# Cross-attention with rotary embeddings followed by a top-two mixture-of-experts layer

A Trainium2 kernel in raw Bass, and a series of changes to it. Each change is traced through the code, then its result is given.

The kernel runs five engines side by side, each tracing its own unrolled sequence of steps from -8 to 72, and a second sequence for the expert slots. In the first, PE projects queries and keys into `bank_a` or `bank_b`, ScalarE's `swap` writes the rotated half into `turned`, VectorE forms `rc` and `rs`, and Pool (VectorE's `split` at -6 and -5) adds them and splits the sum into three bf16 `parts`. Those parts feed score matmuls, whose maxima VectorE reduces into `M` for the softmax. In the second, PE, ScalarE and VectorE compute each slot's expert product, Pool scatters `ys` into `results`, and `combine` adds the gated rows into `X`. Hand-placed semaphores such as `s_proj`, `s_turn`, `s_rope`, `s_p1` and `s_S`, counted per step or per head, order every hand-over between engines and every reuse of a buffer or bank.

## The inputs

The reference program's inputs, by name, type and shape:

~~~text
x: float32 [64, 64, 256]
ctx_2048: float32 [64, 64, 256]
L0_xattn_Wq: float32 [64, 64]
L0_xattn_bq: float32 [64]
L0_xattn_Wk: float32 [64, 64]
L0_xattn_bk: float32 [64]
L0_xattn_Wv: float32 [64, 64]
L0_xattn_bv: float32 [64]
L0_xattn_Wo: float32 [64, 64]
L0_xattn_bo: float32 [64]
L0_ffn_Wr: float32 [16, 256]
L0_ffn_bias: float32 [16]
L0_ffn_Wg: float32 [16, 256, 128]
L0_ffn_Wu: float32 [16, 256, 128]
L0_ffn_Wd: float32 [16, 128, 256]
L0_ffn_sWg: float32 [256, 128]
L0_ffn_sWu: float32 [256, 128]
L0_ffn_sWd: float32 [128, 256]
~~~

## The kernel

This version passes the check below. Parts that the changes do not touch are left out, as marked.

~~~python
import itertools
from contextlib import ExitStack
import concourse.bass as bass
from concourse import mybir
ALU = mybir.AluOpType
ACT = mybir.ActivationFunctionType
AX = mybir.AxisListType
F32 = mybir.dt.float32
BF16 = mybir.dt.bfloat16
I32 = mybir.dt.int32
class Step:
    def __init__(self, r, i=None, turn=4):
        self.r, self.i, self.turn = r, i, turn
    def batch(self, off=0):
        return self.r + off if self.i is None else self.turn * self.i + (self.r + off)
    def pair(self, off=0):
        h = (self.r + off) // 2
        return h if self.i is None else self.turn // 2 * self.i + h
    def mod(self, n, off=0):
        return (self.r + off) % n
    def odd_pair(self, off=0):
        return (self.r + off) // 2 % 2
    def value(self, per_batch, add):
        v = per_batch * self.r + add
        return v if self.i is None else (self.turn * per_batch) * self.i + v
    def pairs(self, off, per=1, add=0):
        v = per * ((self.r + off) // 2) + add
        return v if self.i is None else (self.turn // 2 * per) * self.i + v
    def turns(self, off, n, per, add=0):
        v = per * ((self.r + off) // n) + add
        return v if self.i is None else (self.turn // n * per) * self.i + v
    def has(self, off, n=64):
        return self.i is not None or 0 <= self.r + off < n
def wait(eng, sem, value, most=None):
    if isinstance(value, int):
        if most is not None:
            value = min(value, most)
        if value <= 0:
            return
    eng.wait_ge(sem, value)
def xattn_moe(nc, x, ctx_in, w6, bias6, rope, ident_in, w_router, b_router, w_gu, w_down,
              shared_gu, shared_down, counts, below, out):
    NB, C, T = 64, 64, 256
    P = 128
    H, D = 8, 8
    ORDER = (0, 2, 4, 6, 1, 3, 5, 7)
    NP = NB // 2
    PARTS = 3
    KR = PARTS * PARTS * D
    MROW = 96
    SCALE = float(D) ** -0.5
    EPS = 1e-5
    E, I = 16, 128
    TT = NP
    NS = 79
    SLOT_NUMBERS = 80
    ROW = T + 4
    BIG = 1024.0
    REGION = 4224
    BLANK = E * REGION
    RING = 12
    GROUP = 4
    SIZES = (4,) * 7 + (2, 2)
    GROUPS = len(SIZES)
    W = GROUP * E
    NC = GROUPS * E
    def first_of(g):
        return sum(SIZES[:g])
    def ranked(g, ops):
        return 1 + sum(16 + n for n in SIZES[:g]) + ops
    def placed(g, k):
        return ranked(g, 12 + SIZES[g] + 2 * k + 2)
    EARLY = 28
    SPOTS = ((64, 3), (64, 5), (64, 7), (65, 3), (65, 6), (66, 3), (67, 4), (68, 1), (68, 4), (68, 6), (69, 1), (69, 4),
             (69, 6), (70, 0), (70, 2), (70, 4), (70, 6), *((71, k) for k in range(8)), *((72, k) for k in range(6)))
    def slots_for(g):
        return (2 * P * first_of(g + 1) + E * (P - 1)) // P
    LATE_COPY = 28
    PLACED = [(8 * g + 17, 6) for g in range(6)] + [(62, 6), (66, 4), (69, 2)]
    slots = nc.dram_tensor("slots", (BLANK + P, ROW), F32, kind="Internal").ap()
    results = nc.dram_tensor("results", (2 * TT * P, T), F32, kind="Internal").ap()
    SLOTS = PARTS + 2 * PARTS - 1
    WIDE = 62
    scratch = nc.dram_tensor("parts", (NP, SLOTS, P, T), BF16, kind="Internal").ap()
    with ExitStack() as stack:
        def sb(name, shape, dt=F32):
            return stack.enter_context(nc.sbuf_tensor(name, shape, dt))
        def psum(name):
            return stack.enter_context(nc.psum_tensor(name, [P, 512], F32))
        def sem(name):
            return stack.enter_context(nc.semaphore(name))
        X = sb("X", [P, NP, T])
# ... lines 93 to 115 left out
        QK = sb("QK", [P, 8, H, T], BF16)
        Q = [QK[:, i] for i in range(4)]
        K = [QK[:, 4 + i] for i in range(4)]
        M = sb("M", [P, 2, 2 * H])
# ... lines 120 to 122 left out
        V = [wide[:, 1024 * i:1024 * i + 1024].rearrange("p (s b h e) -> p s b h e", s=2, b=2, h=H) for i in range(2)]
        Pr = [sb(f"Pr{i}", [P, 2 * T]) for i in range(H)]
        Vcols = [wide[:, 1024 * i:1024 * i + 1024] for i in range(2)]
        O = sb("O", [P, T])
        rden = sb("rden", [P, 16])
        On = [sb(f"On{i}", [P, 2, P]) for i in range(2)]
        OT = sb("OT", [P, T])
# ... lines 130 to 146 left out
        LG = sb("LG", [P, TT * E])
        route_sb = sb("route_sb", [P, 6, W])
        CU = sb("CU", [P, GROUPS + 1, W])
# ... lines 150 to 177 left out
        bank_a = psum("bank_a")
        bank_b = psum("bank_b")
        def bank_of_scores(r, k):
            return (bank_st + bank_s)[(H * (r - WIDE) + k) % 5] if r >= WIDE else bank_st[k % 2]
        tile_bank = (bank_a, bank_b)
        up_bank, mid_bank, down_bank = bank_st, (bank_o, bank_s[2]), bank_s[0:2]
        taken = [((n - 11) % 16 % 3, 1)[(n - 11) % 16 == 15] for n in range(2 * H)]
        S_BANK = (taken[:H], taken[H:])
        S_BACK = [[next(d for d in range(1, 9) if taken[H * m + k - d] == taken[H * m + k]) for k in range(H)]
                  for m in range(2)]
        s_x = [sem(f"s_xin{g}") for g in range(8)]
        s_w = sem("s_w")
        s_zero = sem("s_zero")
        s_pad = sem("s_pad")
        s_padc = sem("s_padc")
        s_wd = sem("s_wd")
# ... lines 194 to 210 left out
        s_vp = sem("s_vp")
        s_rope = sem("s_rope")
        s_dim = sem("s_dim")
        s_bias = sem("s_bias")
        s_wqk = sem("s_wqk")
        s_turn = sem("s_turn")
        s_qk = sem("s_qk")
        s_p1 = sem("s_p1")
        s_r1 = sem("s_r1")
        s_p2 = sem("s_p2")
        s_pt = sem("s_pt")
        s_S = sem("s_S")
        s_red = sem("s_red")
# ... lines 224 to 291 left out
        FIRST, LAST = -8, 73
        DRAIN = 64
        LOOP = None
        def steps(eng, step, first=FIRST, loop=LOOP, last=LAST, turn=4):
            for b in range(first, loop[0] if loop else last):
                step(Step(b, None, turn))
            if not loop:
                return
            with eng.Fori(loop[0] // turn, loop[1] // turn) as i:
                for r in range(turn):
                    step(Step(r, i, turn))
            for b in range(loop[1], last):
                step(Step(b, None, turn))
        def implied(eng, at, sem_, value):
            if at.r < 16 or at.r >= NS:
                wait(eng, sem_, value)
        SWAP_APART = 1
        LN1 = (0, 1, 2, 4, 8, 14, 20, 26, 32)
        BY_ROOT = 3
        SCALED = {1: 3, 5: 4, 7: 5, 9: 6, 11: 7}
        BATCHES, NORMED = {-3: (0, 1), -2: ()}, {-6: (0, 1), -4: ()}
        PAD = 64
        MINUS = -1.0058441162109375
        Qf, Kf = [q.bitcast(F32) for q in Q], [k.bitcast(F32) for k in K]
        STORES = {}
# ... lines 317 to 328 left out
        def held_by_stores(r):
            return sum(any(what == "store" for what, *_ in STORES[q]) for q in STORES if q <= r)
        def shared_tile(at, k):
            return SPOTS.index((at.r, k)) if (at.r, k) in SPOTS else -1
# ... lines 333 to 337 left out
        def apart(eng):
            eng.wait_ge(s_w, 32)
# ... lines 340 to 354 left out
            def load_x(g):
                sp.dma_start(X[:, 4 * g:4 * g + 4, :],
                             x.rearrange("(n p) t -> p n t", p=P)[:, 4 * g:4 * g + 4, :]).then_inc(s_x[g], 16)
# ... lines 358 to 366 left out
            def alone(sem_, value):
                wait(sp, sem_, known(value))
            def known(index):
                if not isinstance(index, int):
                    sp.compute_val(index)
                return index
# ... lines 373 to 401 left out
            def step(at):
                if at.r == -7:
                    sp.dma_start(X[:, 2:4, :], x.rearrange("(n p) t -> p n t", p=P)[:, 2:4, :]).then_inc(s_x[0], 16)
                    sp.dma_start(ident[:], ident_in).then_inc(s_ident, 16)
                    load_x(1)
                    load_x(2)
                if at.r in (2, 4):
                    route_tables(at.r)
                if at.r in (17, 21, 25, 29):
                    weights((at.r - 17) // 4)
                if at.i is None and at.r == 60:
                    late_weights()
                if at.i is None and at.r == DRAIN:
                    expert_weights()
                if at.r % 2 == 0 and at.has(8):
                    pair = known(at.pair(8))
                    alone(s_proj, at.value(1, 6))
                    load(ctx_k, s_ck, at, 8, pair)
                if at.r % 2 == 0 and at.has(4):
                    pair = known(at.pair(4))
                    alone(s_vp, at.pairs(4, add=-1))
                    load(ctx_v, s_cv, at, 4, pair)
                if at.i is None and at.r == -3:
                    sp.wait_ge(s_pad, 3)
                    sp.wait_ge(s_padc, 3)
                    sp.wait_ge(s_zero, 10)
                for batch in BATCHES.get(at.r, (at.r + 3,) if at.has(3) else ()):
                    c, pair = batch % 4, batch // 2
                    alone(s_ptw[2 * (pair % 2)], 16 * (pair // 2 + 1))
                    alone(s_ptw[2 * (pair % 2) + 1], 32 * (pair // 2 + 1))
                    alone(s_ST, H * (batch - 3))
                    read_parts(sp, Q[c], batch, 0)
                    if batch:
                        read_parts(sp, K[c], batch, 1)
                if at.has(1):
                    if at.r in STORES and at.r < DRAIN:
                        sp.wait_ge(s_stored, held_by_stores(at.r))
                    alone(s_tme, at.value(1, 2))
                    c = at.mod(4, 1)
                    m = at.mod(2, 1)
                    sp.dma_start(Q[c][MROW:MROW + 2].rearrange("r h t -> r (h t)"), Mt[:, m, :]).then_inc(s_mr[m], 16)
                if at.has(5):
                    pair = known(at.pair(5))
                    alone(s_pt, at.value(1, 6))
                    qk_ = at.mod(2, 5)
                    write_parts(sp, pair, qk_)
                    if qk_ and at.r != -4:
                        write_parts(sp, pair, qk_, 1)
                if at.r in (-3, -1, 1, 3, 5):
                    load_x(3 + (at.r + 3) // 2)
# ... lines 452 to 508 left out
        def _(pool):
# ... lines 510 to 562 left out
            def split_maxima(at):
                c = at.mod(2)
                wait(pool, s_red, at.value(8, 24))
                wait(pool, s_TM, at.value(1, 1))
                nc.gpsimd.tensor_tensor(Mb[:, c, 0, :], M[:, c, :], newton[:, 2:3].to_broadcast([P, 2 * H]),
                                        ALU.subtract).then_inc(s_hi, 1)
                wait(pool, s_hi, at.value(1, 3))
                nc.gpsimd.tensor_tensor(Mb[:, c, 1, :], M[:, c, :], Mb[:, c, 0, :],
                                        ALU.subtract).then_inc(s_msp, 1)
            def step(at):
                if at.r % 2 == 0 and at.has(-4):
                    p = at.odd_pair(-4)
                    y, t = vv[:, p, 3:4], newton[:, 0:1]
                    if at.pair(-4) % GROUP == 0:
                        wait(pool, s_second, 16 * (at.pair(-4) - RING + GROUP))
                    wait(pool, s_guess, at.pairs(-4, add=1))
                    nc.gpsimd.tensor_tensor(y, vv[:, p, 0:1], newton[:, 1:2], ALU.pow).then_inc(s_nw, 1)
                    wait(pool, s_nw, at.pairs(-4, 3, 1))
                    nc.gpsimd.tensor_tensor(t, mv2[:, p, 0:1], y, ALU.mult).then_inc(s_nw, 1)
                    wait(pool, s_nw, at.pairs(-4, 3, 2))
                    nc.gpsimd.tensor_tensor(vv[:, p, 0:1], newton[:, 2:3], t, ALU.subtract).then_inc(s_nw, 1)
                if at.r in SCALED:
                    scales(SCALED[at.r])
                for what, g, k, first, end in STORES.get(at.r, ()):
                    if what == "number":
                        number(g, k)
                    else:
                        scatter(g, k, first, end)
                if at.r in STORES and at.r < DRAIN:
                    nc.gpsimd.memset(stored, 0.0).then_inc(s_stored, 1)
                if at.r == -2:
                    split_maxima(at)
                if at.has(6) and at.r >= -4:
                    p, h = at.odd_pair(6), at.mod(2)
                    wait(pool, s_rope, at.value(1, 7))
                    wait(pool, s_pt, at.value(1, 5))
                    nc.gpsimd.tensor_tensor(qk[:, h], rc[:, h], rs[:, h], ALU.add).then_inc(s_qk, 1)
                    wait(pool, s_ptw[at.mod(4, 6)], at.turns(6, 4, 32 if h else 16))
                    nc.gpsimd.tensor_tensor(parts[:, p, h, 0, :], rc[:, h], rs[:, h], ALU.add).then_inc(s_p1, 1)
                    wait(pool, s_p1, at.value(1, 7))
                    nc.gpsimd.tensor_tensor(rest[:, h], qk[:, h], parts[:, p, h, 0, :], ALU.subtract).then_inc(s_r1, 1)
                if at.has(2) and at.r != -2:
                    split_maxima(at)
                if at.has(6) and at.r >= -4:
                    p, h = at.odd_pair(6), at.mod(2)
                    nc.gpsimd.tensor_tensor(parts[:, p, h, 1, :], qk[:, h], parts[:, p, h, 0, :],
                                            ALU.subtract).then_inc(s_p2, 1)
                    wait(pool, s_p2, at.value(1, 7))
                    wait(pool, s_r1, at.value(1, 7))
                    nc.gpsimd.tensor_tensor(parts[:, p, h, 2, :], rest[:, h], parts[:, p, h, 1, :],
                                            ALU.subtract).then_inc(s_pt, 1)
            steps(pool, step)
            for k in range(2):
                scatter(8, k, 30, 32)
            def put(at):
                if at.has(-4, NS):
                    wait(pool, s_ye, at.value(1, -3))
                    pool.indirect_dma_start(
                        out=results, out_offset=bass.IndirectOffsetOnAxis(
                            ap=ids_out[:, at.mod(8, -4):at.mod(8, -4) + 1], axis=0),
                        in_=ys[at.mod(8, -4)], in_offset=None,
                        bounds_check=2 * TT * P - 1, oob_is_err=False).then_inc(s_put[at.mod(8, -4)], 16)
            steps(pool, put, 0, None, NS + 4)
        @block.scalar
        def _(act):
            def root(n):
                first, end = LN1[n:n + 2]
                act.wait_ge(s_mv1, end)
                nc.scalar.activation(std1[:, first:end], mv1[:, first:end, 1], ACT.Sqrt, bias=eps[:, 0:1]).then_inc(s_std1, 1)
            def copy_pad(i):
                act.wait_ge(s_pad, 3)
                nc.scalar.activation(Kf[i][PAD:P], Kf[0][PAD:P], ACT.Copy).then_inc(s_padc, 1)
            def swap(at, half):
                bank = bank_a if at.r == -5 else bank_b
                wait(act, s_proj, at.value(1, 7))
                wait(act, s_rope, at.value(1, 6))
                nc.scalar.activation(turned[C * half:C * half + C], bank[C - C * half:P - C * half, 0:T],
                                     ACT.Copy).then_inc(s_turn, 1)
            for b in range(2):
                act.dma_start(by_dim[C * b:C * b + C],
                              ident_in.rearrange("(d b h) c -> b d (h c)", d=D, b=2)[b]).then_inc(s_dim, 16)
            root(0)
            def shared_silu(n):
                wait(act, s_sa, n - 1)
# ... lines 647 to 749 left out
        def _(dve):
# ... lines 751 to 755 left out
            def stats(first, end):
                for p in range(first, end + 1):
                    if p < end:
                        if p % 4 == 0 or p == first:
                            dve.wait_ge((s_x0, s_x1)[p] if p < 2 else s_x[p // 4], 16)
                        wait(dve, s_mv1, p - 1)
                        nc.vector.bn_stats(st1[:, p % 2, :], X[:, p, :]).then_inc(s_st1, 1)
                    if p > first:
                        dve.wait_ge(s_st1, p)
                        nc.vector.bn_aggr(mv1[:, p - 1, :], st1[:, (p - 1) % 2, :]).then_inc(s_mv1, 1)
            def scales(n):
# ... lines 767 to 770 left out
                nc.vector.scalar_tensor_tensor(shift1[:, first:end], mv1[:, first:end, 0], -1.0,
                                               rstd1[:, first:end], ALU.mult, ALU.mult).then_inc(s_rstd1, 1)
            stats(0, 1)
            scales(0)
# ... lines 775 to 780 left out
            for n in range(1, 3):
                nc.vector.memset(*pads[n]).then_inc(s_pad, 1)
            dve.wait_ge(s_w, 32)
            def split(h):
                first, second, third = (parts[:, 0, h, n, :] for n in range(3))
                dve.wait_ge(s_rope, h + 1)
                nc.vector.tensor_tensor(qk[:, h], rc[:, h], rs[:, h], ALU.add).then_inc(s_qk, 1)
                nc.vector.tensor_tensor(first, rc[:, h], rs[:, h], ALU.add).then_inc(s_p1, 1)
                dve.wait_ge(s_qk, h + 1)
                dve.wait_ge(s_p1, h + 1)
                nc.vector.tensor_tensor(second, qk[:, h], first, ALU.subtract).then_inc(s_p2, 1)
                nc.vector.tensor_tensor(rest[:, h], qk[:, h], first, ALU.subtract).then_inc(s_r1, 1)
                dve.wait_ge(s_p2, h + 1)
                dve.wait_ge(s_r1, h + 1)
                nc.vector.tensor_tensor(third, rest[:, h], second, ALU.subtract).then_inc(s_pt, 1)
            done = [ranked(GROUPS, 0)]
            def then(ins):
# ... lines 798 to 800 left out
            def by_expert(t):
                return t[:].rearrange("p (n e) -> p n e", e=E)
            def over_experts(v, n=TT):
                return v.rearrange("p (n o) -> p n o", o=1).to_broadcast([P, n, E])
            def numbers(size):
                return cnt[:, 0:E].rearrange("p (o e) -> p o e", o=1).to_broadcast([P, size, E])
            def by_group(v):
                return v.rearrange("p (g e) -> p g e", e=E)
            def in_groups(v):
                return v.rearrange("p (o e) -> p o e", o=1).to_broadcast([P, GROUPS, E])
# ... lines 811 to 861 left out
            DUE = {(60, 5): (6, range(0, 2)), (60, 7): (6, range(2, 4)), (61, 1): (6, range(4, 6)),
# ... lines 863 to 868 left out
            SPREAD = {(0, 6): (0,), (0, 7): (1,), (1, 0): (2,), (1, 1): (3,), (1, 6): (4,), (1, 7): (5,),
# ... lines 870 to 878 left out
            def shared_products(n, first, end):
                if first <= n - 1 < end:
                    j = n - 1
                    wait(dve, s_sd, j - 1)
                    wait(dve, s_ssi, j + 1)
                    nc.vector.tensor_tensor(aT[j % 2][:, 0:P], sg[:, j % 2, 0:I], up_bank[j % 2][:, I:2 * I],
                                            ALU.mult).then_inc(s_sa, 1)
                if first <= n - 3 < end:
                    j = n - 3
                    wait(dve, s_sd, j + 1)
                    nc.vector.tensor_tensor(X[:, j, :], X[:, j, :], down_bank[j % 2][:, 0:T],
                                            ALU.add).then_inc(s_sx, 1)
# ... lines 891 to 928 left out
            TABLES = {(69, 5): (0, 1, 2, 3), (69, 7): (4, 5, 6), (70, 1): (7, 8, 9), (70, 3): (10, 11, 12)}
            def variance(pair):
                wait(dve, s_mv2, pair + 1)
                nc.vector.tensor_scalar(vv[:, pair % 2, 0:1], mv2[:, pair % 2, 1:2], EPS, None, ALU.add).then_inc(s_guess, 1)
            STATS = {((p - 10) // 2, 4 * (p % 2) + 3): p for p in range(4, NP)}
            def step(at):
                for k in range(H):
                    if at.r % 2 == 1 and at.has(-3) and k == 3:
                        wait(dve, s_x2, at.pairs(-3, add=1))
                    if at.r % 2 == 1 and at.has(-3) and k == 4:
                        wait(dve, s_st2, at.pairs(-3, add=1))
                    if at.has(2):
                        c = at.mod(2)
                        wait(dve, s_S, at.value(8, 16 + k + 1))
                        if k == 0:
                            wait(dve, s_msp, at.value(1, 1))
                        nc.vector.tensor_reduce(M[:, c, 2 * ORDER[k]:2 * ORDER[k] + 2],
                                                bank_s[S_BANK[c][k]][:].rearrange("p (a s) -> p a s", a=2),
                                                AX.X, ALU.max).then_inc(s_red, 1)
                    if k == 2 and at.r % 2 == 1 and at.has(-3):
                        pair = at.pair(-3)
                        xp = X[:, bass.ds(pair, 1), :].rearrange("p a t -> p (a t)")
                        wait(dve, s_WO, at.pairs(-3, add=1))
                        nc.vector.scalar_tensor_tensor(xp, bank_b[:, 0:T], beff[:, 0:1], xp,
                                                       ALU.add, ALU.add).then_inc(s_x2, 1)
# ... lines 954 to 962 left out
                    if k == (3 if at.r == DRAIN else 2) and at.r % 2 == 0 and at.has(-6):
                        if at.i is None and at.r == 6:
                            dve.wait_ge(s_wr, 64)
                            constants()
                        wait(dve, s_lg, at.pairs(-6, add=1))
                        apart(dve)
                        nc.vector.tensor_tensor(LG[:, bass.ds(E * at.pair(-6), E)], bank_b[:, 0:E],
                                                br[:], ALU.add).then_inc(s_lge, 1)
                    if k == 5 and at.has(-1):
# ... lines 972 to 979 left out
                        if half == 0:
                            wait(dve, s_BT, at.pairs(-1, add=-1))
                        nc.vector.tensor_tensor(
                            On[at.odd_pair(-1)][:, :, C * half:C * half + C]
                            .rearrange("p a (j g e) -> p a j g e", g=2, e=D), o[:, :, :, :, 0:D],
                            rden[:].rearrange("p (a j g o) -> p a j g o", a=2, g=2, o=1)
                            .to_broadcast([P, 2, H // 2, 2, D]),
                            ALU.mult).then_inc(s_On, 1)
                    if k == 5 and at.has(6):
                        h = at.mod(2)
                        wait(dve, s_turn, at.value(2, 14))
                        wait(dve, s_p1, at.value(1, 5))
                        if at.r == -6:
                            dve.wait_ge(s_bias, 1)
                            nc.vector.tensor_copy(bias_qk[:], bank_o[:, 2:6]).then_inc(s_bias, 1)
                            dve.wait_ge(s_bias, 2)
                        bank = bank_a if at.r == -5 else bank_b
                        nc.vector.scalar_tensor_tensor(rc[:, h, :], bank[:, 0:T], bias_qk[:, 2 * h:2 * h + 1],
                                                       tab[:, 0, :], ALU.add, ALU.mult)
                        nc.vector.scalar_tensor_tensor(rs[:, h, :], turned[:], bias_qk[:, 2 * h + 1:2 * h + 2],
                                                       tab[:, 1, :], ALU.add, ALU.mult).then_inc(s_rope, 1)
                    if (at.r, k) in STATS:
                        stats(STATS[at.r, k], STATS[at.r, k] + 1)
                    n = shared_tile(at, k)
                    shared_products(n, 0, EARLY)
                    g, ops = due(at, k)
                    for n in ops:
# ... lines 1007 to 1012 left out
                    if (at.r, k) == (71, 1):
                        dve.wait_ge(s_PV, 2 * NB)
                        dve.wait_ge(s_BT, NP)
                        nc.vector.tensor_tensor(prob[:, 1, :], m1[:, 1, :], m1[:, 0, :], ALU.subtract)
                        nc.vector.tensor_tensor(by_expert(Lm), by_expert(LG), over_experts(m1[:, 0, :]),
                                                ALU.subtract).then_inc(s_ex, 1)
                if at.r in (-6, -5):
                    split(at.r + 6)
# ... lines 1021 to 1023 left out
                if at.r == -3:
                    dve.wait_ge(s_ident, 16)
                    nc.vector.tensor_copy(ident_b[:], ident[:]).then_inc(s_ident_b, 1)
                    dve.wait_ge(s_bo, 1)
                    nc.vector.tensor_tensor(beff[:], bank_o[:, 0:1], bias[:, 4:5], ALU.add).then_inc(s_beff, 1)
            steps(dve, step)
            def product(at, n, base):
                if at.has(-1, n):
                    implied(dve, at, s_h, at.value(1, base - 2))
                    wait(dve, s_si, at.value(1, base))
                    nc.vector.tensor_tensor(ar[at.mod(2, -1)][:], sg[:, at.mod(2, -1), 0:I],
                                            up_bank[at.mod(2, -1)][:, I:2 * I], ALU.mult).then_inc(s_a, 1)
            def slot_products(at):
                if at.r < 2:
                    dve.wait_ge(s_t, at.r + 1)
                    nc.vector.tensor_copy(xTs[at.r][:], tile_bank[at.r][:, 0:2 * P]
                                          .rearrange("p (c n) -> p c n", c=2)).then_inc(s_te, 1)
                product(at, NS, 0)
                if at.has(-1, NS):
                    wait(dve, s_put[at.mod(8, -1)], at.turns(-1, 8, 16))
                    nc.vector.tensor_copy(ids_out[:, at.mod(8, -1):at.mod(8, -1) + 1],
                                          xg[:, at.mod(8, -1), T:T + 1].bitcast(I32)).then_inc(s_idc, 1)
                if at.has(-4, NS):
                    wait(dve, s_d, at.value(1, -3))
                    implied(dve, at, s_put[at.mod(8, -4)], at.turns(-4, 8, 16))
                    nc.vector.tensor_copy(ys[at.mod(8, -4)], down_bank[at.mod(2)][:, 0:T]).then_inc(s_ye, 1)
            def gates(n):
                dve.wait_ge(s_ex, 3)
                if n == 0:
                    then(nc.vector.tensor_reduce(prob[:, 2, :], by_expert(Le), AX.X, ALU.add))
                if n == 1:
                    then(nc.vector.reciprocal(prob[:, 3, :], prob[:, 2, :]))
                if n == 2:
                    then(nc.vector.tensor_tensor(prob[:, 1, :], prob[:, 0, :], prob[:, 3, :], ALU.mult))
                if n == 3:
                    then(nc.vector.scalar_tensor_tensor(prob[:, 2, :], prob[:, 3, :], 1e-9, prob[:, 1, :], ALU.add, ALU.add))
                if n == 4:
                    then(nc.vector.reciprocal(prob[:, 0, :], prob[:, 2, :]))
                if n == 5:
                    nc.vector.tensor_tensor(gate[:, 0, :], prob[:, 3, :], prob[:, 0, :], ALU.mult)
                    then(nc.vector.tensor_tensor(gate[:, 1, :], prob[:, 1, :], prob[:, 0, :], ALU.mult))
            def combine(g, j):
                k, n = j // SIZES[g], j % SIZES[g]
                p = first_of(g) + n
                if j == 0:
                    dve.wait_ge(s_y[g % 3], 32 * (g // 3 + 1))
                    dve.wait_ge(s_sx, first_of(g + 1))
                if k == 1:
                    dve.wait_ge(s_hs, p + 1)
                nc.vector.scalar_tensor_tensor(X[:, p, :], pair_in[:, g % 3, k, n, :], gate[:, k, p:p + 1], X[:, p, :],
                                               ALU.mult, ALU.add).then_inc((s_hs, s_comb)[k], 1)
            def step_of_slots(at):
                slot_products(at)
                if 12 <= at.r < 18:
                    gates(at.r - 12)
                g, j = (at.r - 33) // 8, (at.r - 33) % 8
                if 0 <= g < 6:
                    combine(g, j)
                if at.r >= 80:
                    for j in range(2 * (at.r - 80), 2 * (at.r - 79)):
                        combine(6, j)
            steps(dve, step_of_slots, 0, None, NS + 4)
            dve.wait_ge(s_d, NS)
            for j in range(6, 8):
                combine(6, j)
            for n in range(EARLY + 1, TT + 3):
                shared_products(n, EARLY, TT)
            for g in range(7, GROUPS):
                for j in range(2 * SIZES[g]):
                    combine(g, j)
        @block.tensor
        def _(pe):
            pe.wait_ge(s_wd, 32)
            def held(at, bank, main):
                for sem_, value, most in ((main,) if at.i is not None else (main, *readers(at, bank))):
                    wait(pe, sem_, value, most)
            def readers(at, bank):
                even = at.r % 2 == 0
                if bank is bank_a:
                    return ((s_tme, at.value(1, 1), NB), (s_On, at.value(1, -1), NB),
                            (s_Ve, at.pairs(0 if even else 1, add=1), NP))
                last, norm = (-4, -8) if even else (-3, -7)
                return ((s_rope, at.value(1, 6), NB), (s_BTe, at.pairs(last, add=1), NP),
                        (s_x2, at.pairs(-4 if even else -5, add=1), NP),
                        (s_xte, at.pairs(norm if even else -7, add=1), NP), (s_lge, at.pairs(norm, add=1), NP))
            def shared_matmuls(n, first, end):
                if first <= n < end:
                    wait(pe, s_sa, n - 1)
                    wait(pe, s_xte, n + 1)
                    for u in range(2):
                        for c in range(2):
                            last = nc.tensor.matmul(up_bank[n % 2][:, I * u:I * u + I], sgu[:, c, I * u:I * u + I],
                                                    xT_all[:, n, c, :], start=(c == 0), stop=(c == 1))
                    last.then_inc(s_sg, 1)
                if first <= n - 2 < end:
                    j = n - 2
                    wait(pe, s_sa, j + 1)
                    wait(pe, s_sx, j - 1)
                    nc.tensor.matmul(down_bank[j % 2][:, 0:T], aT[j % 2][:, 0:P], sd[:],
                                     start=True, stop=True).then_inc(s_sd, 1)
            def values(at, group):
                off = -group
                wait(pe, s_exp, at.value(8, 8 * off + 4 * group + 4))
                if group == 0:
                    wait(pe, s_Ve, at.pairs(0, add=1))
                    wait(pe, s_Oe, at.value(1, 0))
                b = at.mod(2, off)
                for chunk in range(2):
                    for j in range(4):
                        first = 32 * (H * (2 * chunk + b) + 2 * j + group) - (D + 1) * group
                        last = nc.tensor.matmul(bank_o[32 * j:32 * j + 32, 0:T],
                                                Vcols[at.odd_pair(off)][:, first:first + 32],
                                                Pr[4 * group + j][:, T * chunk:T * chunk + T],
                                                start=(group == 0 and chunk == 0), stop=(group == 1 and chunk == 1))
                last.then_inc(s_PV, 1)
            def step(at):
                even = at.r % 2 == 0
                if at.r == -3:
                    pe.wait_ge(s_rope, 1)
                    nc.tensor.matmul(bank_o[:, 0:1], w[:, 5, :], bias[:, 5:6], start=True, stop=True).then_inc(s_bo, 1)
                if at.r == -2:
                    pe.wait_ge(s_rope, 2)
                if at.r == -1:
                    pe.wait_ge(s_ident_b, 1)
                if at.r == 0:
                    pe.wait_ge(s_beff, 1)
                for k in range(H):
                    if at.has(2):
                        c = at.mod(4, 2)
                        if k == 0:
                            v = 32 * ((at.r + 2) // 4 + 1)
                            wait(pe, s_stk[c], v if at.i is None else 32 * at.i + v)
                        wait(pe, s_red, at.value(8, 16 + k + 1 - S_BACK[at.mod(2)][k]))
                        for t in range(2):
                            last = nc.tensor.matmul(bank_s[S_BANK[at.mod(2)][k]][:, T * t:T * t + T],
                                                    Q[c][0:KR, ORDER[k], P * t:P * t + P], K[c][0:KR, ORDER[k], :],
                                                    start=True, stop=True)
                        last.then_inc(s_S, 1)
                    if k == 4 and at.has(6):
                        p = at.odd_pair(6)
                        if even:
                            wait(pe, s_xn, at.pairs(6, add=1))
                            held(at, bank_b, (s_lge, at.pairs(-6, add=1), NP))
                        else:
                            wait(pe, s_ck[p], at.turns(5, 4, 16, 16))
                            if at.r > -5:
                                held(at, bank_b, (s_x2, at.pairs(-3, add=1), NP))
# ... lines 1171 to 1174 left out
                        nc.tensor.matmul(bank[:, 0:T], w_qk[:, 0 if even else 1, :], source[:, p, :],
                                         start=True, stop=True).then_inc(s_proj, 1)
                        if at.r == -6:
                            pe.wait_ge(s_dim, 32)
                            pe.wait_ge(s_w, 32)
                            nc.tensor.matmul(bank_o[:, 2:6], by_dim[:], bias[:, 0:4],
                                             start=True, stop=True).then_inc(s_bias, 1)
                    if at.has(0):
                        c = at.mod(4)
                        if k == 0:
                            m = at.mod(2)
                            v = 16 * (at.r // 2 + 1)
                            wait(pe, s_mr[m], v if at.i is None else 32 * at.i + v)
                        wait(pe, s_exp, at.value(8, k - 4 if (at.r, k) >= (WIDE, 5) else k - 1 if (at.r, k) < (WIDE, 2) else 0))
                        if (at.r, k) == (WIDE, 2):
                            pe.wait_ge(s_red, H * NB)
                        for s in range(2):
                            last = nc.tensor.matmul(bank_of_scores(at.r, k)[:, T * s:T * s + T],
                                                    K[c][0:MROW + 2, ORDER[k], P * s:P * s + P],
                                                    Q[c][0:MROW + 2, ORDER[k], :], start=True, stop=True)
                        last.then_inc(s_ST, 1)
                    if not even and k == 1 and at.has(-3):
                        held(at, bank_b, (s_BTe, at.pairs(-3, add=1), NP))
                        nc.tensor.matmul(bank_b[:, 0:T], w[:, 5, :], OT[:], start=True, stop=True).then_inc(s_WO, 1)
                    if even and k == (3 if at.r == DRAIN else 2) and at.has(-6):
                        if at.i is None and at.r == 6:
                            pe.wait_ge(s_wr, 64)
                        held(at, bank_b, (s_xte, at.pairs(-6, add=1), NP))
# ... lines 1203 to 1208 left out
                        if (at.r - 1, 6) in PLACED:
                            wait(pe, s_rt, placed(PLACED.index((at.r - 1, 6)), 1) - 1)
                        held(at, bank_a, (s_On, at.value(1, -1), NB) if even else (s_Ve, at.pairs(1, add=1), NP))
                        nc.tensor.transpose(bank_a[:].bitcast(BF16)[0:4 * H, 0:P],
                                            Mb[:, at.mod(2, 1)].rearrange("p a h -> p (a h)"),
                                            ident_b[:]).then_inc(s_TM, 1)
                    if k == 2 and at.has(-1):
                        values(at, 1)
                    if k == 4 and at.has(-1):
                        wait(pe, s_Oe, at.value(1, 0))
                        held(at, bank_a, (s_tme, at.value(1, 2), NB))
                        if (at.r - 1, 6) in PLACED and not at.has(1):
                            wait(pe, s_rt, placed(PLACED.index((at.r - 1, 6)), 1) - 1)
                        for t in range(2):
                            last = nc.tensor.transpose(bank_a[:, P * t:P * t + P], O[:, P * t:P * t + P], ident[:])
                        last.then_inc(s_T1, 1)
                    if k == 6 and at.has(0):
                        values(at, 0)
                    if even and k == 6 and at.has(-2):
                        wait(pe, s_On, at.value(1, 0))
                        held(at, bank_b, (s_rope, at.value(1, 7), NB))
                        if at.i is None:
                            wait(pe, s_lge, at.pairs(-6, add=1))
                        for t in range(2):
                            last = nc.tensor.transpose(bank_b[:, P * t:P * t + P], On[at.odd_pair(-2)][:, t, :], ident[:])
                        last.then_inc(s_BT, 1)
                    if even and k == 7 and at.has(2):
                        p = at.odd_pair(2)
                        wait(pe, s_cv[p], at.turns(2, 4, 16, 16))
                        held(at, bank_a, (s_On, at.value(1, 0), NB))
                        if at.i is None:
                            wait(pe, s_tme, at.value(1, 2))
                        for s in range(2):
                            last = nc.tensor.matmul(bank_a[:, P * s:P * s + P], ctx_v[:, p, P * s:P * s + P],
                                                    w[:, 4, :], start=True, stop=True)
                        last.then_inc(s_vp, 1)
                    if not even and k == 7 and at.has(-5):
                        wait(pe, s_xs, at.pairs(-5, add=1))
                        held(at, bank_b, (s_rope, at.value(1, 7), NB))
                        if at.i is None:
                            wait(pe, s_x2, at.pairs(-3, add=1), NP)
                        for c in range(2):
                            last = nc.tensor.transpose(bank_b[:, P * c:P * c + P],
                                                       ring[:, at.pair(-5) % RING, P * c:P * c + P], ident[:])
                        last.then_inc(s_xt, 1)
                    g = PLACED.index((at.r, k)) if (at.r, k) in PLACED else -1
                    if g >= 0:
# ... lines 1256 to 1259 left out
                        nc.tensor.matmul(bank_a[:, 0:cols], low[:, 1, :], CU[:, g, 0:cols], start=False,
                                         stop=True).then_inc(s_pos, 1)
                        if g == GROUPS - 1:
                            nc.tensor.matmul(bank_a[:, 256 - NC:256], low[:, 1, :], CU[:, 1:GROUPS + 1, 0:E],
                                             start=True, stop=True).then_inc(s_carry, 1)
                    if (at.r, k) == (70, 5):
                        pe.wait_ge(s_tab, 13)
# ... lines 1267 to 1271 left out
                    if n == 0:
                        pe.wait_ge(s_late, 32)
                        pe.wait_ge(s_exp, H * NB)
                        pe.wait_ge(s_red, H * NB)
                    shared_matmuls(n, 0, EARLY)
            pe.wait_ge(s_zero, 7)
# ... lines 1278 to 1315 left out
            def slot_rows(at):
                wait(pe, s_xg[at.mod(8)], at.turns(0, 8, 16, 16))
                return xg[:, at.mod(8), :]
# ... lines 1319 to 1341 left out
def kernel(**inputs):
# ... lines 1343 to 1345 left out
    H, D, T = 8, 8, 256
    x = np.ascontiguousarray(np.asarray(inputs["x"]).reshape(4096, T))
    ctx = np.ascontiguousarray(np.asarray(inputs["ctx_2048"]).reshape(4096, T))
    def by_channel(a, turn=0):
        v = np.asarray(a).reshape(H, D, *np.asarray(a).shape[1:])
        return np.roll(v, -turn, axis=1).swapaxes(0, 1).reshape(np.asarray(a).shape)
# ... lines 1352 to 1357 left out
    ang = np.arange(T, dtype=np.float32)[None, :] * np.tile(freq, 2)[:, None]
    sign = np.where(np.arange(D) < D // 2, -1.0, 1.0).astype(np.float32)[:, None]
    one = np.stack([np.cos(ang), np.sin(ang) * sign], axis=1).astype(np.float32)
    rope = np.tile(np.repeat(one, H, axis=0), (2, 1, 1))
    arrays = {"x_dram": x, "ctx_dram": ctx, "w6": np.ascontiguousarray(w6),
              "bias6": np.ascontiguousarray(np.tile(b6, (2, 1))), "rope": np.ascontiguousarray(rope),
              "ident_dram": np.eye(128, dtype=np.float32)}
    m = {n: np.asarray(inputs["L0_ffn_" + n]) for n in ("Wr", "bias", "Wg", "Wu", "Wd", "sWg", "sWu", "sWd")}
    E, P = 16, 128
# ... lines 1367 to 1369 left out
    arrays |= {
        "w_router": np.ascontiguousarray(m["Wr"].T), "b_router": np.tile(m["bias"][None], (P, 1)),
        "w_gu": np.concatenate([m["Wg"], m["Wu"]], axis=2), "w_down": np.ascontiguousarray(m["Wd"]),
        "s_gu": np.concatenate([m["sWg"], m["sWu"]], axis=1), "s_down": np.ascontiguousarray(m["sWd"]),
        "counts": np.tile(counts, (P, 1)), "below": below,
    }
    nc = bacc.Bacc("TRN2", target_bir_lowering=False, num_devices=1)
    args = [nc.dram_tensor(n, a.shape, mybir.dt.from_np(a.dtype), kind="ExternalInput").ap() for n, a in arrays.items()]
    out = nc.dram_tensor("out", (4096, T), F32, kind="ExternalOutput").ap()
# ... lines 1379 to 1382 left out
~~~

## The check

Each version is built for the chip and then run in the instruction-level simulator with its race detector on. The run must end, and the outputs must be finite and agree with the reference within bounds. A version can fail by a data race (a PSUM bank conflict among them), a semaphore race, a deadlock, NaN or inf, wrong values, a read of memory that it has not written, or a refusal by the build. The simulator fills memory that was never written with NaN and refuses most reads of bytes that still belong to an earlier tile.

## Change 1, to the kernel above

~~~diff
--- before.py
+++ after.py
@@ -214,6 +214,7 @@
         s_bias = sem("s_bias")
         s_wqk = sem("s_wqk")
         s_turn = sem("s_turn")
+        s_rs = sem("s_rs")
         s_qk = sem("s_qk")
         s_p1 = sem("s_p1")
         s_r1 = sem("s_r1")
@@ -594,7 +595,11 @@
                     split_maxima(at)
                 if at.has(6) and at.r >= -4:
                     p, h = at.odd_pair(6), at.mod(2)
+                    wait(pool, s_turn, at.value(2, 14))
+                    wait(pool, s_p1, at.value(1, 5))
+                    nc.gpsimd.tensor_tensor(rs[:, h], turned[:], tab[:, 1, :], ALU.mult).then_inc(s_rs, 1)
                     wait(pool, s_rope, at.value(1, 7))
+                    wait(pool, s_rs, at.value(1, 7))
                     wait(pool, s_pt, at.value(1, 5))
                     nc.gpsimd.tensor_tensor(qk[:, h], rc[:, h], rs[:, h], ALU.add).then_inc(s_qk, 1)
                     wait(pool, s_ptw[at.mod(4, 6)], at.turns(6, 4, 32 if h else 16))
@@ -635,9 +640,13 @@
             def swap(at, half):
                 bank = bank_a if at.r == -5 else bank_b
                 wait(act, s_proj, at.value(1, 7))
-                wait(act, s_rope, at.value(1, 6))
-                nc.scalar.activation(turned[C * half:C * half + C], bank[C - C * half:P - C * half, 0:T],
-                                     ACT.Copy).then_inc(s_turn, 1)
+                wait(act, s_rs, at.value(1, 6))
+                if at.r == -6:
+                    act.wait_ge(s_bias, 2)
+                own = slice(C * half, C * half + C)
+                h = at.mod(2)
+                nc.scalar.activation(turned[own], bank[C - C * half:P - C * half, 0:T], ACT.Identity,
+                                     bias=bias_qk[own, 2 * h + 1:2 * h + 2]).then_inc(s_turn, 1)
             for b in range(2):
                 act.dma_start(by_dim[C * b:C * b + C],
                               ident_in.rearrange("(d b h) c -> b d (h c)", d=D, b=2)[b]).then_inc(s_dim, 16)
@@ -784,6 +793,7 @@
             def split(h):
                 first, second, third = (parts[:, 0, h, n, :] for n in range(3))
                 dve.wait_ge(s_rope, h + 1)
+                dve.wait_ge(s_rs, h + 1)
                 nc.vector.tensor_tensor(qk[:, h], rc[:, h], rs[:, h], ALU.add).then_inc(s_qk, 1)
                 nc.vector.tensor_tensor(first, rc[:, h], rs[:, h], ALU.add).then_inc(s_p1, 1)
                 dve.wait_ge(s_qk, h + 1)
@@ -987,17 +997,20 @@
                             ALU.mult).then_inc(s_On, 1)
                     if k == 5 and at.has(6):
                         h = at.mod(2)
-                        wait(dve, s_turn, at.value(2, 14))
+                        wait(dve, s_proj, at.value(1, 7))
                         wait(dve, s_p1, at.value(1, 5))
                         if at.r == -6:
                             dve.wait_ge(s_bias, 1)
                             nc.vector.tensor_copy(bias_qk[:], bank_o[:, 2:6]).then_inc(s_bias, 1)
                             dve.wait_ge(s_bias, 2)
+                        wait(dve, s_turn, at.value(2, 14))
+                        wait(dve, s_p1, at.value(1, 5))
                         bank = bank_a if at.r == -5 else bank_b
                         nc.vector.scalar_tensor_tensor(rc[:, h, :], bank[:, 0:T], bias_qk[:, 2 * h:2 * h + 1],
-                                                       tab[:, 0, :], ALU.add, ALU.mult)
-                        nc.vector.scalar_tensor_tensor(rs[:, h, :], turned[:], bias_qk[:, 2 * h + 1:2 * h + 2],
-                                                       tab[:, 1, :], ALU.add, ALU.mult).then_inc(s_rope, 1)
+                                                       tab[:, 0, :], ALU.add, ALU.mult).then_inc(s_rope, 1)
+                        if at.r < -4:
+                            wait(dve, s_turn, at.value(2, 14))
+                            nc.vector.tensor_tensor(rs[:, h, :], turned[:], tab[:, 1, :], ALU.mult).then_inc(s_rs, 1)
                     if (at.r, k) in STATS:
                         stats(STATS[at.r, k], STATS[at.r, k] + 1)
                     n = shared_tile(at, k)
@@ -1103,7 +1116,7 @@
                     return ((s_tme, at.value(1, 1), NB), (s_On, at.value(1, -1), NB),
                             (s_Ve, at.pairs(0 if even else 1, add=1), NP))
                 last, norm = (-4, -8) if even else (-3, -7)
-                return ((s_rope, at.value(1, 6), NB), (s_BTe, at.pairs(last, add=1), NP),
+                return ((s_rope, at.value(1, 6), NB), (s_turn, at.value(2, 12), 2 * NB), (s_BTe, at.pairs(last, add=1), NP),
                         (s_x2, at.pairs(-4 if even else -5, add=1), NP),
                         (s_xte, at.pairs(norm if even else -7, add=1), NP), (s_lge, at.pairs(norm, add=1), NP))
             def shared_matmuls(n, first, end):
@@ -1143,6 +1156,7 @@
                     nc.tensor.matmul(bank_o[:, 0:1], w[:, 5, :], bias[:, 5:6], start=True, stop=True).then_inc(s_bo, 1)
                 if at.r == -2:
                     pe.wait_ge(s_rope, 2)
+                    pe.wait_ge(s_turn, 4)
                 if at.r == -1:
                     pe.wait_ge(s_ident_b, 1)
                 if at.r == 0:
@@ -1227,6 +1241,7 @@
                     if even and k == 6 and at.has(-2):
                         wait(pe, s_On, at.value(1, 0))
                         held(at, bank_b, (s_rope, at.value(1, 7), NB))
+                        wait(pe, s_turn, at.value(2, 14), 2 * NB)
                         if at.i is None:
                             wait(pe, s_lge, at.pairs(-6, add=1))
                         for t in range(2):
@@ -1245,6 +1260,7 @@
                     if not even and k == 7 and at.has(-5):
                         wait(pe, s_xs, at.pairs(-5, add=1))
                         held(at, bank_b, (s_rope, at.value(1, 7), NB))
+                        wait(pe, s_turn, at.value(2, 14), 2 * NB)
                         if at.i is None:
                             wait(pe, s_x2, at.pairs(-3, add=1), NP)
                         for c in range(2):
~~~

The change adds the bias to `turned` on ScalarE, moves the product into `rs` to GpSimd from `at.r` of -4 on, and counts it with a new semaphore `s_rs`. Two things are to be checked: whether ScalarE and VectorE reads of `bank_a` and `bank_b` stay apart and finish before PE overwrites them, and whether `s_rs`, `s_turn` and `s_p1` order every write and read of `turned` and `rs`.

In `swap` ScalarE awaits `s_proj` of `at.r + 7`, reads both halves and adds 2 to `s_turn`. VectorE reads the bank for `rc` behind `wait(dve, s_turn, at.value(2, 14))`, which counts both halves, so the reads never overlap. At -6 VectorE copies `bias_qk` before that wait, so ScalarE's `act.wait_ge(s_bias, 2)` is met. PE refills `bank_b` behind both readers: `readers` asks `s_rope` for `at.r + 6` and `s_turn` for `2 * at.r + 12`, the previous step, and the transposes at `k` of 6 and 7 ask for this step. `bank_a`, read at -5, is guarded at -2 by counts of 2 and 4.

`s_rs` rises once a step, from VectorE at -6 and -5 and from Pool afterwards. `swap` awaits `at.r + 6`, so the previous product has read `turned`. Pool's product awaits both halves through `s_turn`, and `s_p1` of `at.r + 5`, the last add that read `rs[:, h]` two steps back. The adds await `s_rs` of `at.r + 7`, and `split` awaits `h + 1`.

Verdict: it passes the check.

Result: the version passed the check.

## Change 2, on top of change 1

~~~diff
--- before.py
+++ after.py
@@ -997,8 +997,6 @@
                             ALU.mult).then_inc(s_On, 1)
                     if k == 5 and at.has(6):
                         h = at.mod(2)
-                        wait(dve, s_proj, at.value(1, 7))
-                        wait(dve, s_p1, at.value(1, 5))
                         if at.r == -6:
                             dve.wait_ge(s_bias, 1)
                             nc.vector.tensor_copy(bias_qk[:], bank_o[:, 2:6]).then_inc(s_bias, 1)
@@ -1009,7 +1007,6 @@
                         nc.vector.scalar_tensor_tensor(rc[:, h, :], bank[:, 0:T], bias_qk[:, 2 * h:2 * h + 1],
                                                        tab[:, 0, :], ALU.add, ALU.mult).then_inc(s_rope, 1)
                         if at.r < -4:
-                            wait(dve, s_turn, at.value(2, 14))
                             nc.vector.tensor_tensor(rs[:, h, :], turned[:], tab[:, 1, :], ALU.mult).then_inc(s_rs, 1)
                     if (at.r, k) in STATS:
                         stats(STATS[at.r, k], STATS[at.r, k] + 1)
@@ -1116,7 +1113,7 @@
                     return ((s_tme, at.value(1, 1), NB), (s_On, at.value(1, -1), NB),
                             (s_Ve, at.pairs(0 if even else 1, add=1), NP))
                 last, norm = (-4, -8) if even else (-3, -7)
-                return ((s_rope, at.value(1, 6), NB), (s_turn, at.value(2, 12), 2 * NB), (s_BTe, at.pairs(last, add=1), NP),
+                return ((s_rope, at.value(1, 6), NB), (s_BTe, at.pairs(last, add=1), NP),
                         (s_x2, at.pairs(-4 if even else -5, add=1), NP),
                         (s_xte, at.pairs(norm if even else -7, add=1), NP), (s_lge, at.pairs(norm, add=1), NP))
             def shared_matmuls(n, first, end):
@@ -1156,7 +1153,6 @@
                     nc.tensor.matmul(bank_o[:, 0:1], w[:, 5, :], bias[:, 5:6], start=True, stop=True).then_inc(s_bo, 1)
                 if at.r == -2:
                     pe.wait_ge(s_rope, 2)
-                    pe.wait_ge(s_turn, 4)
                 if at.r == -1:
                     pe.wait_ge(s_ident_b, 1)
                 if at.r == 0:
@@ -1241,7 +1237,6 @@
                     if even and k == 6 and at.has(-2):
                         wait(pe, s_On, at.value(1, 0))
                         held(at, bank_b, (s_rope, at.value(1, 7), NB))
-                        wait(pe, s_turn, at.value(2, 14), 2 * NB)
                         if at.i is None:
                             wait(pe, s_lge, at.pairs(-6, add=1))
                         for t in range(2):
@@ -1260,7 +1255,6 @@
                     if not even and k == 7 and at.has(-5):
                         wait(pe, s_xs, at.pairs(-5, add=1))
                         held(at, bank_b, (s_rope, at.value(1, 7), NB))
-                        wait(pe, s_turn, at.value(2, 14), 2 * NB)
                         if at.i is None:
                             wait(pe, s_x2, at.pairs(-3, add=1), NP)
                         for c in range(2):
~~~

The change removes VectorE's waits on `s_proj` and `s_p1` ahead of the `bias_qk` copy, its second wait on `s_turn`, and PE's waits on `s_turn`. Two things are to be checked: whether `s_bias` alone orders the copy into `bias_qk` after the matmul into `bank_o[:, 2:6]`, and whether each PE wait on `s_rope` also covers ScalarE's reads of `bank_a` and `bank_b` in `swap`.

At -6 PE's matmul into `bank_o[:, 2:6]` itself carries `.then_inc(s_bias, 1)`, so a count of 1 marks its completion. `dve.wait_ge(s_bias, 1)` stands directly ahead of the copy into `bias_qk`. The dropped `s_proj` wait counted the projection, a different matmul, and the dropped `s_p1` wait asked for -1, which `wait` skips. The projection is still ordered ahead of `rc`: `s_turn` reaches `2 * at.r + 14` only after `swap` has awaited `s_proj` of `at.r + 7`. The `s_p1` wait after the copy remains.

VectorE's `rc` instruction stands behind that `s_turn` wait and carries the one `s_rope` increment of its step. `s_rope` of `at.r + 7` therefore implies `s_turn` of `2 * at.r + 14`, both ScalarE reads. In `readers`, `at.r + 6` implies `2 * at.r + 12`; at -2, 2 implies 4; the cap of 64 implies 128. Each equals the number dropped.

The `rs` product at -6 and -5 follows the same `s_turn` wait in VectorE's queue, so its removed repeat was already met.

Verdict: it passes the check.

Result: the version passed the check.

## Change 3, on top of change 2

~~~diff
--- before.py
+++ after.py
@@ -604,12 +604,12 @@
                     nc.gpsimd.tensor_tensor(qk[:, h], rc[:, h], rs[:, h], ALU.add).then_inc(s_qk, 1)
                     wait(pool, s_ptw[at.mod(4, 6)], at.turns(6, 4, 32 if h else 16))
                     nc.gpsimd.tensor_tensor(parts[:, p, h, 0, :], rc[:, h], rs[:, h], ALU.add).then_inc(s_p1, 1)
-                    wait(pool, s_p1, at.value(1, 7))
-                    nc.gpsimd.tensor_tensor(rest[:, h], qk[:, h], parts[:, p, h, 0, :], ALU.subtract).then_inc(s_r1, 1)
                 if at.has(2) and at.r != -2:
                     split_maxima(at)
                 if at.has(6) and at.r >= -4:
                     p, h = at.odd_pair(6), at.mod(2)
+                    wait(pool, s_p1, at.value(1, 7))
+                    nc.gpsimd.tensor_tensor(rest[:, h], qk[:, h], parts[:, p, h, 0, :], ALU.subtract).then_inc(s_r1, 1)
                     nc.gpsimd.tensor_tensor(parts[:, p, h, 1, :], qk[:, h], parts[:, p, h, 0, :],
                                             ALU.subtract).then_inc(s_p2, 1)
                     wait(pool, s_p2, at.value(1, 7))
@@ -1089,12 +1089,9 @@
                 g, j = (at.r - 33) // 8, (at.r - 33) % 8
                 if 0 <= g < 6:
                     combine(g, j)
-                if at.r >= 80:
-                    for j in range(2 * (at.r - 80), 2 * (at.r - 79)):
-                        combine(6, j)
             steps(dve, step_of_slots, 0, None, NS + 4)
             dve.wait_ge(s_d, NS)
-            for j in range(6, 8):
+            for j in range(8):
                 combine(6, j)
             for n in range(EARLY + 1, TT + 3):
                 shared_products(n, EARLY, TT)
~~~

The change moves GpSimd's `s_p1` wait and subtraction into `rest` after `split_maxima`, and runs every `combine(6, j)` after the slot steps. Two things are to be checked: whether `s_r1` and `s_p1` still order `rest[:, h]`, `qk[:, h]` and `parts` around the moved subtraction, and whether the remaining slot steps can finish without the `s_hs` and `s_comb` increments of `combine(6, j)`.

`split_maxima` reads `M` and writes `Mb`. Behind it, `wait(pool, s_p1, at.value(1, 7))` still precedes the subtraction; that count is this step's write of `parts[:, p, h, 0, :]`, queued after the `qk[:, h]` add, so both operands are complete. `s_r1` still reaches `at.r + 7` before `parts[:, p, h, 2, :]` reads `rest[:, h]`, a read that already stood behind `split_maxima`. The reader two steps back is covered by `s_pt` of `at.r + 5`.

In the version it starts from, `combine(6, j)` with `j` of 0 to 5 ran at 80 to 82, each time after `slot_products(at)`. `SIZES[6]` is 4, so `j` of 0 to 3 raise `s_hs` and 4 to 7 raise `s_comb`. The first of these `s_comb` increments followed `s_d` of 79, which is `NS`, and still does. Only the four `s_hs` increments move behind slot products, two of them behind those of 81 and all four behind those of 82, which await `s_d` and `s_put`; the product that brings `s_a` to 79 is issued at 79. `combine` awaits `s_hs` at `k == 1`, and `range(8)` still runs `j` of 0 to 3 first.

Verdict: it passes the check.

Result: the version passed the check.

## Change 4, on top of change 2

~~~diff
--- before.py
+++ after.py
@@ -997,6 +997,8 @@
                             ALU.mult).then_inc(s_On, 1)
                     if k == 5 and at.has(6):
                         h = at.mod(2)
+                        wait(dve, s_turn, at.value(2, 14))
+                        wait(dve, s_p1, at.value(1, 5))
                         if at.r == -6:
                             dve.wait_ge(s_bias, 1)
                             nc.vector.tensor_copy(bias_qk[:], bank_o[:, 2:6]).then_inc(s_bias, 1)
~~~

The change adds VectorE waits on `s_turn` and `s_p1` at `k == 5`, ahead of the `at.r == -6` block that copies `bank_o[:, 2:6]` into `bias_qk`. Two things are to be checked: whether the `s_p1` count can be reached from earlier steps alone, and whether `swap` can raise `s_turn` to its count at `at.r == -6` before VectorE makes that copy and its `s_bias` increment.

The new `s_p1` wait asks for `at.value(1, 5)`. At -6 and -5 that is -1 and 0, which `wait` skips. From -4 on, `split` and then Pool give one increment per step, so the write two steps back brings the count. Earlier steps alone meet it.

The new `s_turn` wait asks for 2 at -6, and both increments come from the two halves in `swap`. There ScalarE awaits `s_proj` of 1, which PE's projection gives, skips `s_rs` at 0, and reaches `act.wait_ge(s_bias, 2)`. PE's matmul into `bank_o[:, 2:6]` supplies the first `s_bias` increment. The second belongs to `nc.vector.tensor_copy(bias_qk[:], bank_o[:, 2:6])`, which now stands behind the `s_turn` wait in VectorE's program.

So VectorE holds with `s_turn` at 0 of 2, in front of the copy, and ScalarE holds with `s_bias` at 1 of 2, in front of the first `s_turn` increment. Each needs the other. Pool at -4 needs `s_turn` of 6 and PE at -4 needs `s_rope` of 2, so both stop behind them.

Verdict: it deadlocks.

Result: the version deadlocked.

~~~text
DeadlockException: Deadlock detected!
simulate(): machine quiescent with 14 timeline(s) still parked — deadlock:
  Core 0: ACT waits for DVE, DVE waits for ACT.
  Core 0: ACT is stuck at I-3910 (Activation, kernel.py:648): s_bias (Sem142) is 1 and must be >= 2. DVE I-6974 (TensorCopy, kernel.py:1004) would add 1, but comes 1 instruction after I-6973, where DVE is stuck.
  Core 0: DVE is stuck at I-6973 (EventSemaphore, just before kernel.py:1004): s_turn (Sem144) is 0 and must be >= 2. ACT I-3910 (Activation, kernel.py:648) would add 1, but ACT is stuck at it; 127 more instructions would add to it.
  Core 0: SP is stuck at I-66 (DMACopy, kernel.py:345): s_pt (Sem150) is 0 and must be >= 1. PL I-1811 (TensorTensor, kernel.py:617) would add 1, but comes 8 instructions after I-1799, where PL is stuck; 63 more instructions would add to it.
[cut]
~~~

## Change 5, on top of change 2

~~~diff
--- before.py
+++ after.py
@@ -181,10 +181,8 @@
             return (bank_st + bank_s)[(H * (r - WIDE) + k) % 5] if r >= WIDE else bank_st[k % 2]
         tile_bank = (bank_a, bank_b)
         up_bank, mid_bank, down_bank = bank_st, (bank_o, bank_s[2]), bank_s[0:2]
-        taken = [((n - 11) % 16 % 3, 1)[(n - 11) % 16 == 15] for n in range(2 * H)]
-        S_BANK = (taken[:H], taken[H:])
-        S_BACK = [[next(d for d in range(1, 9) if taken[H * m + k - d] == taken[H * m + k]) for k in range(H)]
-                  for m in range(2)]
+        def scores_bank(r, k):
+            return bank_s[(H * (r + 2) + k) % 3]
         s_x = [sem(f"s_xin{g}") for g in range(8)]
         s_w = sem("s_w")
         s_zero = sem("s_zero")
@@ -604,12 +602,12 @@
                     nc.gpsimd.tensor_tensor(qk[:, h], rc[:, h], rs[:, h], ALU.add).then_inc(s_qk, 1)
                     wait(pool, s_ptw[at.mod(4, 6)], at.turns(6, 4, 32 if h else 16))
                     nc.gpsimd.tensor_tensor(parts[:, p, h, 0, :], rc[:, h], rs[:, h], ALU.add).then_inc(s_p1, 1)
-                    wait(pool, s_p1, at.value(1, 7))
-                    nc.gpsimd.tensor_tensor(rest[:, h], qk[:, h], parts[:, p, h, 0, :], ALU.subtract).then_inc(s_r1, 1)
                 if at.has(2) and at.r != -2:
                     split_maxima(at)
                 if at.has(6) and at.r >= -4:
                     p, h = at.odd_pair(6), at.mod(2)
+                    wait(pool, s_p1, at.value(1, 7))
+                    nc.gpsimd.tensor_tensor(rest[:, h], qk[:, h], parts[:, p, h, 0, :], ALU.subtract).then_inc(s_r1, 1)
                     nc.gpsimd.tensor_tensor(parts[:, p, h, 1, :], qk[:, h], parts[:, p, h, 0, :],
                                             ALU.subtract).then_inc(s_p2, 1)
                     wait(pool, s_p2, at.value(1, 7))
@@ -953,7 +951,7 @@
                         if k == 0:
                             wait(dve, s_msp, at.value(1, 1))
                         nc.vector.tensor_reduce(M[:, c, 2 * ORDER[k]:2 * ORDER[k] + 2],
-                                                bank_s[S_BANK[c][k]][:].rearrange("p (a s) -> p a s", a=2),
+                                                scores_bank(at.r, k)[:].rearrange("p (a s) -> p a s", a=2),
                                                 AX.X, ALU.max).then_inc(s_red, 1)
                     if k == 2 and at.r % 2 == 1 and at.has(-3):
                         pair = at.pair(-3)
@@ -1146,6 +1144,16 @@
                                                 Pr[4 * group + j][:, T * chunk:T * chunk + T],
                                                 start=(group == 0 and chunk == 0), stop=(group == 1 and chunk == 1))
                 last.then_inc(s_PV, 1)
+            def scores(r, k):
+                c = (r + 2) % 4
+                if k == 0:
+                    pe.wait_ge(s_stk[c], 32 * ((r + 2) // 4 + 1))
+                wait(pe, s_red, H * (r + 2) + k + 1 - 3)
+                for t in range(2):
+                    last = nc.tensor.matmul(scores_bank(r, k)[:, T * t:T * t + T],
+                                            Q[c][0:KR, ORDER[k], P * t:P * t + P], K[c][0:KR, ORDER[k], :],
+                                            start=True, stop=True)
+                last.then_inc(s_S, 1)
             def step(at):
                 even = at.r % 2 == 0
                 if at.r == -3:
@@ -1158,17 +1166,15 @@
                 if at.r == 0:
                     pe.wait_ge(s_beff, 1)
                 for k in range(H):
-                    if at.has(2):
-                        c = at.mod(4, 2)
-                        if k == 0:
-                            v = 32 * ((at.r + 2) // 4 + 1)
-                            wait(pe, s_stk[c], v if at.i is None else 32 * at.i + v)
-                        wait(pe, s_red, at.value(8, 16 + k + 1 - S_BACK[at.mod(2)][k]))
-                        for t in range(2):
-                            last = nc.tensor.matmul(bank_s[S_BANK[at.mod(2)][k]][:, T * t:T * t + T],
-                                                    Q[c][0:KR, ORDER[k], P * t:P * t + P], K[c][0:KR, ORDER[k], :],
-                                                    start=True, stop=True)
-                        last.then_inc(s_S, 1)
+                    if at.r == -2 and k == 0:
+                        scores(at.r, 0)
+                    if at.has(2) and k in (0, 1, 5):
+                        scores(at.r, (1, 2, None, None, None, 6)[k])
+                    if k == 6:
+                        if at.has(2):
+                            scores(at.r, 7)
+                        if at.has(3) and at.r > -3:
+                            scores(at.r + 1, 0)
                     if k == 4 and at.has(6):
                         p = at.odd_pair(6)
                         if even:
~~~

The change rotates score matmuls over three banks with `scores_bank`, issues them through `scores` at chosen `k` with the next step's head 0 at `k == 6`, and moves GpSimd's `rest` subtraction after `split_maxima`. Two things are to be checked: whether the `s_red` wait in `scores` keeps each bank until it is reduced, and whether `s_S` rises once per head in the order VectorE reduces them.

Let n be `H * (r + 2) + k`. `scores_bank` picks bank n mod 3, whose previous tenant is n - 3. The wait `H * (r + 2) + k + 1 - 3` asks `s_red` for n - 2 reductions, which include that tenant when heads are reduced in order. The bank itself is kept until it is reduced.

VectorE reduces heads 0 to 7 in turn, awaiting `s_S` of `at.value(8, 16 + k + 1)`. At -2 PE issues head 0, then `(1, 2, None, None, None, 6)[k]` gives heads 1, 2 and 6 at `k` of 0, 1 and 5; at `k == 6` come head 7 and the next step's head 0. `scores` is new in this diff, and none of its calls passes 3, 4 or 5.

Heads 0, 1 and 2 need no `s_red` and bring `s_S` to 3. VectorE reduces them, bringing `s_red` to 3, and at `k` of 3 awaits `s_S` of 4. PE arrives at `scores(-2, 6)` and awaits `s_red` of 4. The fourth reduction needs the fourth `s_S` increment, and that increment stands behind PE's wait, so neither engine moves.

Verdict: it deadlocks.

Result: the version deadlocked.

~~~text
DeadlockException: Deadlock detected!
simulate(): machine quiescent with 18 timeline(s) still parked — deadlock:
  Core 0: PE waits for DVE, DVE waits for PE.
  Core 0: PE is stuck at I-10378 (Matmult, kernel.py:1153): s_red (Sem152) is 3 and must be >= 4. DVE I-7043 (TensorReduce, kernel.py:953) would add 1, but DVE is stuck at it; 508 more instructions would add to it.
  Core 0: DVE is stuck at I-7043 (TensorReduce, kernel.py
~~~
